# A change to a kernel

A Trainium2 kernel in raw Bass. Each change is traced through the code before it is run; then its result is given, and at the end why.

## The inputs

From the reference program:

~~~python
kernel_name = 'mk_xattn_seq_d2_seqx_r8_39a634'
~~~

The reference program's inputs, by name, type and shape:

~~~text
x: float32 [16, 64, 256]
ctx_2048: float32 [16, 64, 256]
mask_BxS2_bf1: bool [16, 64]
L0_xattn_w_qk: float32 [64, 64]
L0_xattn_w_v: float32 [64, 64]
L0_xattn_b_v: float32 [64]
L0_xattn_w_t: float32 [64, 64]
L0_xattn_b_t: float32 [64]
L1_xattn_ln1_w: float32 [256]
L1_xattn_ln1_b: float32 [256]
L1_xattn_q_w: float32 [256, 256]
L1_xattn_q_b: float32 [256]
L1_xattn_k_w: float32 [256, 256]
L1_xattn_k_b: float32 [256]
L1_xattn_v_w: float32 [256, 256]
L1_xattn_v_b: float32 [256]
L1_xattn_cproj_w: float32 [256, 256]
L1_xattn_cproj_b: float32 [256]
L1_xattn_ln2_w: float32 [256]
L1_xattn_ln2_b: float32 [256]
L1_xattn_fc_w: float32 [256, 1024]
L1_xattn_fc_b: float32 [1024]
L1_xattn_proj_w: float32 [1024, 256]
L1_xattn_proj_b: float32 [256]
~~~

## The kernel

This version passes the check below. Parts that the changes do not touch are left out, as marked.

~~~python
from contextlib import ExitStack
import concourse.bass as bass
from concourse import mybir
F32 = mybir.dt.float32
F32R = mybir.dt.float32r
U8 = mybir.dt.uint8
BF16 = mybir.dt.bfloat16
ALU = mybir.AluOpType
ACT = mybir.ActivationFunctionType
AX = mybir.AxisListType
P = 128
BANK = 512
EXP_LN_SET = 6
MASKED = -3.3895313892515355e38
LN_EPS = 1e-5
COLSUM_EPS = 1e-7
LN1_W, LN1_B, Q_B, K_B, V_B, LN2_W, LN2_B = range(0, 14, 2)
FC_B = 14
L0_BV, L0_BT = 22, 23
VEC_ROWS = 24
def xattn_two_layers(nc, A, out):
    B, C, D = A["x"].shape
    H = 16
    HD = D // H
    FF = A["L1_xattn_fc_w"].shape[1]
    N = B // 2
    HALVES = 2
    NH = N // HALVES
    TOK = NH * P
    G = D // P
    J = P // (2 * HD)
    HP = G * J
    M = FF // P
    SCALE = float(HD) ** -0.5
    W = BANK
    WPARTS = 2 * G * FF // W
    with ExitStack() as ctx:
        def sb(name, shape, dt=F32):
            return ctx.enter_context(nc.sbuf_tensor(name, shape, dt))
        def sem(name):
            return ctx.enter_context(nc.semaphore(name))
        wqk = sb("wqk", [C, C])
        wv0 = sb("wv0", [C, C])
        wt0 = sb("wt0", [C, C])
        gram = sb("gram", [P, C])
        wtT = sb("wtT", [P, C])
        wtvT = sb("wtvT", [P, P])
        bv_cols = sb("bv_cols", [P, P])
        wtbv = sb("wtbv", [P, C])
        ident = sb("ident", [P, P])
        ones = sb("ones", [P, P])
        vec0_rows = sb("vec0_rows", [VEC_ROWS - L0_BV, P])
        vec_rows = sb("vec_rows", [L0_BV, P])
        vec = sb("vec", [P, VEC_ROWS])
        parity = sb("parity", [P, 2])
        keys_b = sb("keys_b", [P, G, 2])
        half_power = sb("half_power", [P, 1])
        wq = sb("wq", [P, G, D])
        wk = sb("wk", [P, G, D])
        wv = sb("wv", [P, G, D])
        wc = sb("wc", [P, G, D])
        wstage = sb("wstage", [P, 2, W])
# ... lines 63 to 69 left out
        select = sb("select", [P, 2, C], BF16)
        rows = sb("rows", [P, N, D])
        ys = sb("ys", [P, N, D])
        keys = sb("keys", [P, G, 2, N * P])
        vals = sb("vals", [P, N, 2, HP, 2 * HD])
        gx = sb("gx", [P, 2, D])
        uext = sb("uext", [P, 2, 2, 3 * C])
        us = sb("us", [P, 2, 2, 2, P])
        att = sb("att", [P, 2, 2, 2, D])
# ... lines 79 to 103 left out
        hidT = [sb("hidT_hi", [P, G, N * P], F32R), sb("hidT_lo", [P, G, N * P], F32R)]
        act_ff = ys[:, 0:4, :].rearrange("p (k a) d -> p k (a d)", k=2)
        ff = [sb("ff_hi", [P, M, TOK], F32R), sb("ff_lo", [P, M, TOK], F32R)]
        ctxT = [ff[k][:, 0:G, :] for k in range(2)]
        wk_parts = [ff[k][:, 2:3, :].rearrange("p o (g n) -> p (o g) n", g=G) for k in range(2)]
        wv_parts = [ff[k][:, 3:4, :].rearrange("p o (g n) -> p (o g) n", g=G) for k in range(2)]
        psum = ctx.enter_context(nc.psum_tensor("psum", [P, 8, BANK], F32))
        PROJ0, ENERGY, MIX, WTX, TURN, WARM = 0, 1, 3, 5, 6, 7
        SETUP_WT, SETUP_GRAM, SETUP_WTV, SETUP_VEC0, SETUP_WTBV, SETUP_VEC = 6, 5, 3, 4, 4, 5
        PROBST, HEADS, HIDDEN = 4, 6, 7
        wt_loaded, wqk_loaded, wv0_loaded = sem("wt_loaded"), sem("wqk_loaded"), sem("wv0_loaded")
        vec0_loaded, vec_loaded = sem("vec0_loaded"), sem("vec_loaded")
        x_loaded = [sem(f"x_loaded{i}") for i in range(3)]
        y_loaded = [sem(f"y_loaded{i}") for i in range(3)]
        w_loaded = {k: sem("w_loaded_" + k) for k in ("k", "v", "q", "c", "cb", "pb", "mask")}
        part_loaded = [sem("part_loaded0"), sem("part_loaded1")]
        diag_zeroed, ones_ready, ident_ready, zeros_ready, vals_zeroed, neg_bt_ready = map(sem, (
            "diag_zeroed", "ones_ready", "ident_ready", "zeros_ready", "vals_zeroed", "neg_bt_ready"))
        vec0_turned, vec0_ready, vec_turned, vec_ready, wt_turned, wt_ready = map(sem, (
            "vec0_turned", "vec0_ready", "vec_turned", "vec_ready", "wt_turned", "wt_ready"))
        bv_ready, gram_made, gram_ready, wtv_made, wtv_ready, wtbv_made, wtbv_ready = map(sem, (
            "bv_ready", "gram_made", "gram_ready", "wtv_made", "wtv_ready", "wtbv_made", "wtbv_ready"))
        mask_ready, mask_zeroed, is_row_ready, select_ready, parity_ready, keys_b_ready, stored = map(sem, (
            "mask_ready", "mask_zeroed", "is_row_ready", "select_ready", "parity_ready", "keys_b_ready",
                                                                   "stored"))
        S = {k: sem(k) for k in (
            "part_hi part_lo wk_hi wk_lo wv_hi wv_lo ctx_turned ctx_ready ctx_lo keys_made keys_ready values_made values_ready "
            "gx_made u_made gx_ready u_ready energy_made energy_max energy_exp rowsum_inv scaled_u mixed wtx_made colsum_ln "
            "colsum_inv mix_normed relu_in x_plus x1_ready x1_stats x1_meanvar x1_vareps x1_rstd x1_normed x1_turned "
            "x1t_ready queries_made queries_ready x1_plus_bias scores_made scores_max scores_shifted "
            "probs_exp probs_sum probs_inv probs_ready probs_turned probst_ready heads_made heads_ready attn_made "
            "hidden_ready hid_stats hid_meanvar hid_vareps hid_rstd hid_shift hid_normed hid_turned hidf_ready hid_hi hid_lo "
            "hid_plus_bias fc_made gelu_ready ff_hi ff_lo mlp_made out_ready").split()}
        def wait(eng, name, count):
            if count > 0:
                eng.wait_ge(S[name], count)
        def bank(n):
            return psum[:, n, :]
        def halfbank(n, k):
            return psum[:, n, k * D:(k + 1) * D]
        def col(i):
            return vec[:, i:i + 1]
        def pairs(t, a, b):
            return t[2 * a:2 * b].rearrange("(n e) c m -> (e c) n m", e=2)
        LOADS = [(0, 1), (1, NH), (NH, N)]
        def landed(eng, sems, n):
            for (a, b), s in zip(LOADS, sems):
                if a <= n < b:
                    eng.wait_ge(s, 2 * 16 if sems is y_loaded else 16)
        def rows_of(e):
            return slice(e * C, (e + 1) * C)
        def part(c):
            if c < WPARTS // 2:
                g, b = c * W // FF, c % (FF // W)
                return wstage[:, c % 2, :], wfc[0][:, g, b * W:(b + 1) * W], wfc[1][:, g, b * W:(b + 1) * W]
            m = (c - WPARTS // 2) * (W // D)
            return (wstage[:, c % 2, :].rearrange("p (m n) -> p m n", n=D), wpj[0][:, m:m + W // D, :],
                    wpj[1][:, m:m + W // D, :])
        HEAD_HALVES = [slice(0, H // 2), slice(H // 2, H)]
        scores_ps = psum[:, 0:J, 0:G * P]
        probsT_ps = psum[:, PROBST:PROBST + 2, :].rearrange("p a (b t) -> p (a b) t", t=P)
        GROUPS = [(0, 4, 0), (4, 2, 0), (6, 2, 2)]
        CTX_BANK, KEYS_BANK = [6, 7, 5, 6], [7, 7, 6, 5]
        VALUES_BANK, QUERIES_BANK = [4, 7, 7, 5], [4, 7, 6, 4]
        FC_BANK = [7, 6, 2, 4, 1, 3, 0, 2, 4, 0, 3, 1, 2, 4, 0, 3, 3, 2, 4, 2, 3, 0, 1, 3]
        PROJECT_BANK = [5, 4, 5, 7, 0, 4, 5, 0]
        def group_of(n):
            return next((k, g) for k, g in enumerate(GROUPS) if g[0] <= n < g[0] + g[1])
        def pairs_before(k):
            at, end = GROUPS[k][2], GROUPS[k][2] + GROUPS[k][1]
            return max([f + min(n, end - a) for f, n, a in GROUPS[:k] if a < end and at < a + n], default=0)
        block = ctx.enter_context(nc.Block())
        def load_vec(eng, layer, name, at, done):
            v = A[f"L{layer}_xattn_" + name]
            if layer == 0:
                dst = vec0_rows[at - L0_BV:at - L0_BV + 1, :].rearrange("r (e c) -> r e c", e=2)
                src = v.rearrange("(r o c) -> r o c", r=1, o=1).broadcast_to([1, 2, C])
            else:
                dst, src = vec_rows[at:at + v.shape[0] // P, :], v.rearrange("(r p) -> r p", p=P)
            eng.dma_start(dst, src).then_inc(done, 16)
        def load_once(eng, name, w, done):
            eng.dma_start(w[:], A["L0_xattn_" + name][:, :]).then_inc(done, 16)
        def load_weight(eng, name, w, s):
            eng.dma_start(w[:], A["L1_xattn_" + name].rearrange("(g p) n -> p g n", p=P)).then_inc(w_loaded[s], 16)
        def load_pairs(eng, name, dst, sems, i):
            a, b = LOADS[i]
            eng.dma_start(dst[:, a:b, :], pairs(A[name], a, b)).then_inc(sems[i], 16)
        def load_swapped(eng, i):
            a, b = LOADS[i]
            for e in range(2):
                eng.dma_start(ys[rows_of(1 - e), a:b, :], A["ctx_2048"][2 * a:2 * b].rearrange(
                    "(n e) c m -> e c n m", e=2)[e]).then_inc(y_loaded[i], 16)
        @block.sync
        def _(sp):
            load_once(sp, "w_qk", wqk, wqk_loaded)
            load_once(sp, "w_t", wt0, wt_loaded)
            load_once(sp, "w_v", wv0, wv0_loaded)
            load_pairs(sp, "x", rows, x_loaded, 1)
            load_swapped(sp, 1)
            load_weight(sp, "k_w", wk, "k")
            load_weight(sp, "v_w", wv, "v")
            load_swapped(sp, 2)
            load_pairs(sp, "x", rows, x_loaded, 2)
            for name, at in (("ln1_w", LN1_W), ("ln1_b", LN1_B), ("q_b", Q_B), ("k_b", K_B), ("v_b", V_B),
                             ("ln2_w", LN2_W), ("ln2_b", LN2_B), ("fc_b", FC_B)):
                load_vec(sp, 1, name, at, vec_loaded)
            load_weight(sp, "q_w", wq, "q")
            sp.wait_ge(mask_zeroed, 1)
            for j in range(J):
                sp.dma_start(mask8[32 * j:32 * j + 2, :, :], A["mask_BxS2_bf1"].rearrange(
                    "(n e) k -> e n k", e=2)).then_inc(w_loaded["mask"], 16)
            load_weight(sp, "cproj_w", wc, "c")
            fc = A["L1_xattn_fc_w"].rearrange("(g p) (b n) -> p g b n", p=P, n=W)
            pj = A["L1_xattn_proj_w"].rearrange("(m p) n -> p m n", p=P)
            for c in range(WPARTS):
                wait(sp, "part_lo", c - 1)
                if c < WPARTS // 2:
                    sp.dma_start(wstage[:, c % 2, :], fc[:, c * W // FF, c % (FF // W), :]).then_inc(part_loaded[c % 2], 16)
                else:
                    m = (c - WPARTS // 2) * (W // D)
                    sp.dma_start(wstage[:, c % 2, :].rearrange("p (m n) -> p m n", n=D),
                                 pj[:, m:m + W // D, :]).then_inc(part_loaded[c % 2], 16)
            for n in range(N):
                wait(sp, "out_ready", n + 1)
                sp.dma_start(pairs(out, n, n + 1), rows[:, n:n + 1, :]).then_inc(stored, 16)
            sp.wait_ge(stored, N * 16)
        @block.gpsimd
        def _(pool):
            pool.memset(ones[:], 1.0).then_inc(ones_ready, 1)
            pool.wait_ge(ones_ready, 1)
            pool.affine_select(out=ident[:], in_=ones[:], compare_op=ALU.is_equal, fill=0.0, base=0,
                               pattern=[[-1, P]], channel_multiplier=1).then_inc(ident_ready, 1)
            load_vec(pool, 0, "b_v", L0_BV, vec0_loaded)
            load_vec(pool, 0, "b_t", L0_BT, vec0_loaded)
            pool.memset(uext[:], 1.0).then_inc(zeros_ready, 1)
            pool.memset(half_power[:], -0.5).then_inc(zeros_ready, 1)
            pool.memset(mask8[:], 0).then_inc(mask_zeroed, 1)
            pool.wait_ge(zeros_ready, 2)
            pool.wait_ge(mask_zeroed, 1)
            def inverse_std(name, n):
# ... lines 244 to 250 left out
            def x1_inverse_std(n):
                inverse_std("x1", n)
            def hidden_norm(n):
                inverse_std("hid", n)
                wait(pool, "hid_rstd", n + 1)
                pool.tensor_scalar(shift[:, n % 2, :], mv["hid"][:, n % 2, 0:1], rstd["hid"][:, n % 2, :], -1.0, ALU.mult,
                                   ALU.mult).then_inc(S["hid_shift"], 1)
            def weight_low(s):
                wait(pool, f"w{s}_hi", 1)
                src, parts = (wk, wk_parts) if s == "k" else (wv, wv_parts)
                pool.tensor_tensor(parts[1], src[:], parts[0].bitcast(F32), ALU.subtract).then_inc(S[f"w{s}_lo"], 1)
            def low_part(c):
                wait(pool, "part_hi", c + 1)
                src, hi, lo = part(c)
                pool.tensor_tensor(lo, src, hi.bitcast(F32), ALU.subtract).then_inc(S["part_lo"], 1)
            def scale_u(n, e):
                wait(pool, "rowsum_inv", 2 * n + e + 1)
                if e == 0:
                    wait(pool, "u_ready", n + 1)
                wait(pool, "mixed", 2 * (n - 2) + e + 1)
                for j in range(2):
# ... lines 272 to 274 left out
            def load_biases():
                for name, w, s in (("cproj_b", cproj_b, "cb"), ("proj_b", proj_b, "pb")):
                    src = A["L1_xattn_" + name].rearrange("(o d) -> o d", o=1).broadcast_to([P, D])
                    pool.dma_start(w[:], src).then_inc(w_loaded[s], 16)
            def x_plus_bias(n):
                landed(pool, x_loaded, n)
                if n == 0:
                    pool.wait_ge(vec0_ready, 1)
                wait(pool, "x1_ready", n - 1)
                pool.tensor_scalar(xplus[:, n % 2, :], rows[:, n, :], col(L0_BT), 1.0, ALU.add,
                                   ALU.mult).then_inc(S["x_plus"], 1)
            def x1_plus_bias(n):
                if n == 0:
                    pool.wait_ge(w_loaded["cb"], 16)
                    pool.wait_ge(w_loaded["pb"], 16)
                wait(pool, "x1_normed", n + 1)
                pool.tensor_tensor(rows[:, n, :], rows[:, n, :], cproj_b[:], ALU.add).then_inc(S["x1_plus_bias"], 1)
            def probs_normed(n, i):
                wait(pool, "probs_inv", 2 * n + i + 1)
                half = probs[:, n % 2, i * BANK:(i + 1) * BANK].rearrange("p (h k) -> p h k", k=C)
                pool.tensor_tensor(half, half, pinv[:, n % 2, HEAD_HALVES[i]].unsqueeze(2).broadcast_to([P, H // 2, C]),
                                   ALU.mult).then_inc(S["probs_ready"], 1)
            def hidden_plus_bias(n):
                wait(pool, "hid_normed", n + 1)
                pool.tensor_tensor(rows[:, n, :], rows[:, n, :], proj_b[:], ALU.add).then_inc(S["hid_plus_bias"], 1)
            def hidden_low(n):
                wait(pool, "hid_hi", n + 1)
                cols = slice(n * P, (n + 1) * P)
                pool.tensor_tensor(hidT[1][:, :, cols], hidf[:], hidT[0][:, :, cols].bitcast(F32),
                                   ALU.subtract).then_inc(S["hid_lo"], 1)
# ... lines 305 to 322 left out
        def _(act):
            load_pairs(act, "x", rows, x_loaded, 0)
            load_swapped(act, 0)
            def identity(dst, src, bias, scale, done):
                act.activation(dst, src, ACT.Identity, bias=bias, scale=scale).then_inc(S[done], 1)
            act.add_instruction(mybir.InstLoadActFuncSet(name=nc.get_next_instruction_name(),
                                                         act_func_set_id=EXP_LN_SET, ins=[], outs=[]))
            act.wait_ge(ones_ready, 1)
            for n in range(0, N, NH):
                act.activation(vals[:, n:n + NH].rearrange("p n e h (a d) -> p (n e h a) d", a=1),
                               ones[:, 0:1].unsqueeze(1).broadcast_to([P, NH * 2 * HP, 2 * HD]), ACT.Identity,
                               scale=0.0).then_inc(vals_zeroed, 1)
            def evict_ctx(h, i):
                wait(act, "ctx_turned", 2 * h + i + 1)
                if i == 0:
                    wait(act, "values_made", 2 * h)
                    wait(act, "keys_made", 2 * h)
                act.copy(ctxT[0][:, :, 2 * i * P:2 * (i + 1) * P].rearrange("p g (a t) -> p a g t", a=2),
                         bank(CTX_BANK[2 * h + i]).rearrange("p (a g t) -> p a g t", a=2, g=G)).then_inc(S["ctx_ready"], 1)
            def evict_keys(h, i):
                wait(act, "keys_made", 2 * h + i + 1)
                if h == i == 0:
                    act.wait_ge(keys_b_ready, G)
                for a in range(2):
                    identity(keys[:, i, a, h * TOK:(h + 1) * TOK], bank(KEYS_BANK[2 * h + i]), keys_b[:, i, a:a + 1],
                             parity[:, a:a + 1], "keys_ready")
            def evict_values(h, i):
                wait(act, "values_made", 2 * h + i + 1)
                if h == i == 0:
                    act.wait_ge(vals_zeroed, 2)
                n = NH * h + 2 * i
                for e in range(2):
# ... lines 355 to 359 left out
            def evict_queries(h, g):
                wait(act, "queries_made", G * h + g + 1)
                identity(queries[:, g, h * TOK:(h + 1) * TOK], bank(QUERIES_BANK[2 * h + g]), col(Q_B + g), 1.0,
                         "queries_ready")
            def energy_exp(n, e):
                wait(act, "energy_max", 2 * n + e + 1)
                if e == 0:
                    wait(act, "mixed", 2 * (n - 1))
                for j in range(2):
                    act.activation(att[:, n % 2, e, j, :], halfbank(ENERGY + e, j), ACT.Exp,
                                   bias=nmax[:, n % 2, e, j:j + 1],
                                   accum_out=rsum[:, n % 2, e, j:j + 1]).then_inc(S["energy_exp"], 1)
            def colsum_inv(n):
                wait(act, "mixed", 2 * n + 2)
                wait(act, "colsum_inv", n)
                act.activation(csln[:], halfbank(MIX + n % 2, 1), ACT.Ln, bias=COLSUM_EPS).then_inc(S["colsum_ln"], 1)
                wait(act, "colsum_ln", n + 1)
                wait(act, "mix_normed", n)
                act.activation(csinv[:], csln[:], ACT.Exp, scale=-1.0).then_inc(S["colsum_inv"], 1)
            def norm_weight(n):
# ... lines 380 to 382 left out
                if n == 0:
                    act.wait_ge(vec_ready, 1)
                for g in range(G):
                    identity(x1T[:, g, (n % NH) * P:(n % NH + 1) * P], psum[:, TURN, g * P:(g + 1) * P],
                             col(LN1_B + g), col(LN1_W + g), "x1t_ready")
            def probs_exp(n, i):
                wait(act, "scores_shifted", 2 * n + i + 1)
                half = probs[:, n % 2, i * BANK:(i + 1) * BANK]
                act.activation(half, half, ACT.Exp, scale=SCALE).then_inc(S["probs_exp"], 1)
            def probs_turned(n, k):
                wait(act, "probs_turned", 2 * n + k + 1)
                if k == 0:
                    wait(act, "heads_made", n)
                half = prT[:, k * HP // 2:(k + 1) * HP // 2, :]
                act.copy(half.rearrange("p a t -> p (a t)"), bank(PROBST + k)).then_inc(S["probst_ready"], 1)
            def heads_bias(n):
                wait(act, "heads_made", n + 1)
                wait(act, "attn_made", n)
                for g in range(G):
                    identity(hdT[:, g, :], psum[:, HEADS, g * P:(g + 1) * P], col(V_B + g), 1.0, "heads_ready")
            def hidden_normed(n):
                wait(act, "hid_shift", n + 1)
                wait(act, "hid_turned", n - 1)
                act.activation(hn[:, n % 2, :], rows[:, n, :], ACT.Identity, bias=shift[:, n % 2, :],
                               scale=rstd["hid"][:, n % 2, :]).then_inc(S["hid_normed"], 1)
            def hidden_weight(n):
                wait(act, "hid_turned", n + 1)
                wait(act, "hid_lo", n)
                for g in range(G):
                    identity(hidf[:, g, :], psum[:, HIDDEN, g * P:(g + 1) * P], col(LN2_B + g), col(LN2_W + g),
                             "hidf_ready")
            def hidden_high(n):
                wait(act, "hidf_ready", 2 * n + 2)
                act.copy(hidT[0][:, :, n * P:(n + 1) * P], hidf[:]).then_inc(S["hid_hi"], 1)
            def gelu(k):
                wait(act, "fc_made", k + 1)
                wait(act, "ff_lo", k - 1)
                width = GROUPS[k // M][1] * P
                act.activation(act_ff[:, k % 2, 0:width], psum[:, FC_BANK[k], 0:width], ACT.Gelu_apprx_tanh,
                               bias=col(FC_B + k % M)).then_inc(S["gelu_ready"], 1)
            energy_exp(0, 0); energy_exp(0, 1); energy_exp(1, 0); energy_exp(1, 1); colsum_inv(0)
            energy_exp(2, 0); energy_exp(2, 1); evict_ctx(0, 0); evict_ctx(0, 1); colsum_inv(1)
            energy_exp(3, 0); energy_exp(3, 1); colsum_inv(2); energy_exp(4, 0); energy_exp(4, 1); colsum_inv(3)
            energy_exp(5, 0); energy_exp(5, 1); colsum_inv(4); norm_weight(0); evict_keys(0, 0); norm_weight(1)
            energy_exp(6, 0); energy_exp(6, 1); colsum_inv(5); norm_weight(2); norm_weight(3); evict_keys(0, 1)
            colsum_inv(6); energy_exp(7, 0); evict_queries(0, 0); energy_exp(7, 1); evict_queries(0, 1)
            norm_weight(4); evict_values(0, 0); norm_weight(5); evict_ctx(1, 0); evict_ctx(1, 1)
            probs_exp(0, 0); probs_exp(0, 1); colsum_inv(7); evict_values(0, 1); evict_keys(1, 0)
# ... lines 431 to 433 left out
            probs_turned(1, 1); evict_values(1, 0); heads_bias(1); probs_turned(2, 0); hidden_normed(0)
            probs_exp(4, 0); probs_turned(2, 1); probs_exp(4, 1); hidden_weight(0); heads_bias(2)
            hidden_high(0); probs_turned(3, 0); probs_turned(3, 1); hidden_normed(1); probs_exp(5, 0)
            probs_exp(5, 1); heads_bias(3); probs_turned(4, 0); hidden_weight(1); probs_turned(4, 1)
            hidden_high(1); hidden_normed(2); heads_bias(4); probs_exp(6, 0); probs_turned(5, 0)
            hidden_weight(2); probs_turned(5, 1); hidden_normed(3); hidden_high(2); heads_bias(5)
            hidden_weight(3); hidden_high(3); probs_exp(6, 1); evict_values(1, 1); probs_exp(7, 0)
            probs_exp(7, 1); probs_turned(6, 0); hidden_normed(4); gelu(0); gelu(1); hidden_weight(4)
            probs_turned(6, 1); gelu(2); hidden_normed(5); hidden_high(4); gelu(3); gelu(4); heads_bias(6)
            hidden_weight(5); gelu(5); hidden_high(5); probs_turned(7, 0); gelu(6); gelu(7); probs_turned(7, 1)
            gelu(8); hidden_normed(6); gelu(9); heads_bias(7); gelu(10); gelu(11); gelu(12); hidden_weight(6)
            hidden_normed(7); hidden_high(6); hidden_weight(7); gelu(13); gelu(14); hidden_high(7); gelu(15)
            gelu(16); gelu(17); gelu(18); gelu(19); gelu(20); gelu(21); gelu(22); gelu(23)
        @block.vector
        def _(dve):
            dve.memset(wtvT[:], 0.0).then_inc(diag_zeroed, 1)
            dve.wait_ge(ident_ready, 1)
            dve.tensor_reduce(parity[:], ident[:].rearrange("p (j a d) -> p a j d", a=2, d=HD), AX.XY,
                              ALU.add).then_inc(parity_ready, 1)
            dve.tensor_reduce(is_row[:], ident[:].rearrange("p (j r) -> p r j", r=32)[:, 0:2, :], AX.X,
                              ALU.add).then_inc(is_row_ready, 1)
            dve.wait_ge(is_row_ready, 1)
            dve.tensor_copy(select[:], is_row[:].unsqueeze(2).broadcast_to([P, 2, C])).then_inc(select_ready, 1)
            dve.wait_ge(diag_zeroed, 1)
            def evict_gram():
                dve.wait_ge(gram_made, 1)
                dve.tensor_copy(gram[:], psum[:, SETUP_GRAM, 0:C]).then_inc(gram_ready, 1)
            def evict_wt():
                dve.wait_ge(wt_turned, 1)
                dve.tensor_copy(wtT[:], psum[:, SETUP_WT, 0:C]).then_inc(wt_ready, 1)
            def evict_wtv():
                dve.wait_ge(wtv_made, 1)
                for e in range(2):
                    r = rows_of(e)
                    dve.tensor_copy(wtvT[r, r], psum[r, SETUP_WTV, 0:C]).then_inc(wtv_ready, 1)
            def evict_vec0():
                dve.wait_ge(vec0_turned, 1)
                dve.tensor_copy(vec[:, L0_BV:VEC_ROWS], psum[:, SETUP_VEC0, 0:VEC_ROWS - L0_BV]).then_inc(vec0_ready, 1)
                dve.wait_ge(vec0_ready, 1)
                dve.tensor_scalar(bv_cols[:], ones[:], col(L0_BV), None, ALU.mult).then_inc(bv_ready, 1)
                dve.tensor_scalar(neg_bt[:], col(L0_BT), -1.0, None, ALU.mult).then_inc(neg_bt_ready, 1)
                dve.wait_ge(neg_bt_ready, 1)
            def mean_var(name, n):
                dve.bn_stats(stats[name][:, n % 2, :], rows[:, n, :]).then_inc(S[name + "_stats"], 1)
                wait(dve, name + "_stats", n + 1)
                dve.bn_aggr(mv[name][:, n % 2, :], stats[name][:, n % 2, :]).then_inc(S[name + "_meanvar"], 1)
            def x1_mean_var(n):
                wait(dve, "x1_ready", n + 1)
                wait(dve, "x1_normed", n - 1)
                mean_var("x1", n)
            def evict_wtbv():
                dve.wait_ge(wtbv_made, 1)
                dve.tensor_copy(wtbv[:], psum[:, SETUP_WTBV, 0:C]).then_inc(wtbv_ready, 1)
            def evict_vec():
                dve.wait_ge(vec_turned, 1)
                dve.tensor_copy(vec[:, 0:L0_BV], psum[:, SETUP_VEC, 0:L0_BV]).then_inc(vec_ready, 1)
            def key_biases():
                dve.wait_ge(parity_ready, 1)
                dve.wait_ge(vec_ready, 1)
                for g in range(G):
                    dve.tensor_scalar(keys_b[:, g, :], parity[:], col(K_B + g), None,
                                      ALU.mult).then_inc(keys_b_ready, 1)
            def mask_rows():
                dve.wait_ge(w_loaded["mask"], 16 * J)
                dve.tensor_scalar(maskrow[:], mask8[:], -1.0, -MASKED, ALU.add,
                                  ALU.mult).then_inc(mask_ready, 1)
            def evict_gx(n):
                wait(dve, "gx_made" if n == 0 else "u_made", n + 1)
                dve.tensor_copy(gx[:, n % 2, :], halfbank(PROJ0, 0)).then_inc(S["gx_ready"], 1)
            def evict_u(n):
                wait(dve, "u_made", n + 1)
                wait(dve, "scaled_u", 4 * (n - 1))
                if n == 0:
                    dve.wait_ge(wtbv_ready, 1)
                    dve.wait_ge(zeros_ready, 2)
                dst = uext[:, n % 2, :, :].rearrange("p j (b c) -> p j b c", b=3)[:, :, 0:3:2, :]
                dve.tensor_tensor(dst, halfbank(PROJ0, 1).rearrange("p (j b c) -> p j b c", j=2, b=2),
                                  wtbv[:].rearrange("p (j b c) -> p j b c", j=1, b=1)
                                  .broadcast_to([P, 2, 2, C]), ALU.add).then_inc(S["u_ready"], 1)
            def energy_max(n, e):
                wait(dve, "energy_made", 2 * n + e + 1)
                dve.tensor_reduce(nmax[:, n % 2, e, :], bank(ENERGY + e).rearrange("p (j m) -> p j m", j=2),
                                  AX.X, ALU.max, negate=True).then_inc(S["energy_max"], 1)
            def rowsum_inv(n, e):
                wait(dve, "energy_exp", 2 * (2 * n + e + 1))
                dve.reciprocal(rinv[:, n % 2, e, :], rsum[:, n % 2, e, :]).then_inc(S["rowsum_inv"], 1)
            def mix_normed(n):
                wait(dve, "colsum_inv", n + 1)
                wait(dve, "relu_in", n)
                dve.tensor_tensor(mixn[:], halfbank(MIX + n % 2, 0), csinv[:], ALU.mult).then_inc(S["mix_normed"], 1)
            def relu_in(n):
                wait(dve, "mix_normed", n + 1)
                wait(dve, "wtx_made", n + 1)
                wait(dve, "x1_ready", n - 1)
                dve.tensor_tensor(rin[:, n % 2, :], halfbank(WTX, 0), mixn[:],
                                  ALU.subtract).then_inc(S["relu_in"], 1)
            def residual(n):
                wait(dve, "x_plus", n + 1)
                wait(dve, "relu_in", n + 1)
                dve.scalar_tensor_tensor(rows[:, n, :], rin[:, n % 2, :], neg_bt[:], xplus[:, n % 2, :], ALU.max,
                                         ALU.add).then_inc(S["x1_ready"], 1)
            def x1_norm(n):
                wait(dve, "x1_rstd", n + 1)
                wait(dve, "x1_turned", n - 1)
                dve.tensor_scalar(xn[:, n % 2, :], rows[:, n, :], mv["x1"][:, n % 2, 0:1], rstd["x1"][:, n % 2, :],
                                  ALU.subtract, ALU.mult).then_inc(S["x1_normed"], 1)
            def scores_max(n):
                wait(dve, "scores_made", n + 1)
                dve.tensor_reduce(smax[:].rearrange("p (j i) -> p j i", j=J),
                                  scores_ps.rearrange("p j (i k) -> p j i k", k=C), AX.X,
                                  ALU.max).then_inc(S["scores_max"], 1)
            def scores_shifted(n, i):
# ... lines 546 to 549 left out
                dve.tensor_tensor(probs[:, n % 2, i * BANK:(i + 1) * BANK].rearrange("p (j i k) -> p j i k", j=2, k=C),
                                  scores_ps[:, 2 * i:2 * i + 2].rearrange("p j (i k) -> p j i k", k=C),
                                  smax[:, k].rearrange("p (j i) -> p j i", j=2).unsqueeze(3)
                                  .broadcast_to([P, 2, H // J, C]),
                                  ALU.subtract).then_inc(S["scores_shifted"], 1)
            def sum_of_probs(n, i):
                wait(dve, "probs_exp", 2 * n + i + 1)
                wait(dve, "probs_inv", 2 * (n - 2) + i + 1)
                half = probs[:, n % 2, i * BANK:(i + 1) * BANK].rearrange("p (h k) -> p h k", k=C)
                dve.tensor_reduce(psums[:, n % 2, HEAD_HALVES[i]], half, AX.X, ALU.add).then_inc(S["probs_sum"], 1)
            def inverse_of_sum(n, i):
                wait(dve, "probs_sum", 2 * n + i + 1)
                wait(dve, "probs_ready", 2 * (n - 2) + i + 1)
                dve.reciprocal(pinv[:, n % 2, HEAD_HALVES[i]],
                               psums[:, n % 2, HEAD_HALVES[i]]).then_inc(S["probs_inv"], 1)
            def hidden(n):
                wait(dve, "attn_made", n + 1)
                wait(dve, "x1_plus_bias", n + 1)
                dve.tensor_tensor(rows[:, n, :], halfbank(HEADS, 0), rows[:, n, :],
                                  ALU.add).then_inc(S["hidden_ready"], 1)
            def hidden_mean_var(n):
                wait(dve, "hidden_ready", n + 1)
                wait(dve, "hid_normed", n - 1)
                mean_var("hid", n)
# ... lines 574 to 580 left out
            def weight_high(s):
                dve.wait_ge(w_loaded[s], 16)
                src, parts = (wk, wk_parts) if s == "k" else (wv, wv_parts)
                dve.tensor_copy(parts[0], src[:]).then_inc(S[f"w{s}_hi"], 1)
            def high_part(c):
                dve.wait_ge(part_loaded[c % 2], 16 * (c // 2 + 1))
                src, hi, lo = part(c)
                dve.tensor_copy(hi, src).then_inc(S["part_hi"], 1)
# ... lines 589 to 598 left out
            def result(n):
                wait(dve, "mlp_made", n + 1)
                wait(dve, "hid_plus_bias", n + 1)
                dve.tensor_tensor(rows[:, n, :], halfbank(PROJECT_BANK[n], 0), rows[:, n, :],
                                  ALU.add).then_inc(S["out_ready"], 1)
            evict_gram(); evict_wt(); evict_gx(0); evict_vec0(); evict_wtv(); energy_max(0, 0); evict_wtbv()
            evict_u(0); energy_max(0, 1); weight_high("k"); rowsum_inv(0, 0); evict_gx(1); rowsum_inv(0, 1)
# ... lines 606 to 642 left out
        def _(pe):
            def mm(dst, lhsT, rhs, start=True, stop=True):
                return pe.matmul(dst, lhsT, rhs, start=start, stop=stop)
            pe.wait_ge(ones_ready, 1)
            def keep_warm(k):
                for _ in range(k):
                    mm(psum[:, WARM, 0:P], ones[:], ones[:])
            def make_gram():
                pe.wait_ge(wqk_loaded, 16)
                for e in range(2):
                    ins = mm(psum[rows_of(e), SETUP_GRAM, 0:C], wqk[:], wqk[:])
                ins.then_inc(gram_made, 1)
            def turn_wt():
                pe.wait_ge(ident_ready, 1)
                pe.wait_ge(wt_loaded, 16)
                for e in range(2):
                    ins = mm(psum[rows_of(e), SETUP_WT, 0:C], wt0[:], ident[0:C, 0:C])
                ins.then_inc(wt_turned, 1)
            def make_wtv():
                pe.wait_ge(wv0_loaded, 16)
                pe.wait_ge(wt_ready, 1)
                for e in range(2):
                    ins = mm(psum[rows_of(e), SETUP_WTV, 0:C], wv0[:], wtT[0:C, :])
                ins.then_inc(wtv_made, 1)
            def turn_vec0():
                pe.wait_ge(vec0_loaded, 2 * 16)
                pe.transpose(psum[:, SETUP_VEC0, 0:VEC_ROWS - L0_BV], vec0_rows[:],
                             ident[0:VEC_ROWS - L0_BV, 0:VEC_ROWS - L0_BV]).then_inc(vec0_turned, 1)
            def make_wtbv():
                pe.wait_ge(bv_ready, 1)
                mm(psum[:, SETUP_WTBV, 0:C], bv_cols[0:C, :], wtT[0:C, :]).then_inc(wtbv_made, 1)
            def turn_vec():
                pe.wait_ge(vec_loaded, 8 * 16)
                pe.transpose(psum[:, SETUP_VEC, 0:L0_BV], vec_rows[:],
                             ident[0:L0_BV, 0:L0_BV]).then_inc(vec_turned, 1)
            def make_gx(n):
                if n == 0:
                    pe.wait_ge(gram_ready, 1)
                landed(pe, x_loaded, n)
                for e in range(2):
                    ins = mm(psum[rows_of(1 - e), PROJ0, 0:D], gram[rows_of(e), :], rows[rows_of(e), n, :])
                ins.then_inc(S["gx_made"], 1)
            def make_u(n):
                if n == 0:
                    pe.wait_ge(wtv_ready, 2)
                for j in range(2):
                    ins = mm(psum[:, PROJ0, D + j * P:D + (j + 1) * P], rows[:, n, j * P:(j + 1) * P], wtvT[:])
                ins.then_inc(S["u_made"], 1)
            def proj(n):
                make_gx(n)
                make_u(n)
            def proj_and_wtx(n, k):
                wtx(k)
                make_gx(n)
                make_u(n)
            def energy(n):
                wait(pe, "gx_ready", n + 1)
                landed(pe, y_loaded, n)
                for j in range(2):
                    for e in range(2):
                        r = rows_of(1 - e)
                        ins = mm(halfbank(ENERGY + e, j), ys[r, n, j * P:(j + 1) * P], gx[r, n % 2, :])
                        if j == 1:
                            ins.then_inc(S["energy_made"], 1)
            def mix(n):
                wait(pe, "scaled_u", 4 * (n + 1))
                for part in range(2):
                    for j in range(2):
                        for e in range(2):
                            cols = rows_of(e ^ part)
                            ins = mm(psum[rows_of(e), MIX + n % 2, part * D:(part + 1) * D], us[:, n % 2, e, j, cols],
                                     att[:, n % 2, e, j, :], j == 0, j == 1)
                            if j == part == 1:
                                ins.then_inc(S["mixed"], 1)
            def wtx(n):
                if n == 0:
                    pe.wait_ge(wt_ready, 1)
                landed(pe, x_loaded, n)
                for e in range(2):
                    ins = mm(psum[rows_of(e), WTX, 0:D], wtT[rows_of(e), :], rows[rows_of(e), n, :])
                ins.then_inc(S["wtx_made"], 1)
            def turn_x1(n):
                wait(pe, "x1_normed", n + 1)
                for g in range(G):
                    ins = pe.transpose(psum[:, TURN, g * P:(g + 1) * P], xn[:, n % 2, g * P:(g + 1) * P], ident[:])
                ins.then_inc(S["x1_turned"], 1)
            def turn_ctx(h, i):
                for a in range(2):
                    n = NH * h + 2 * i + a
                    landed(pe, y_loaded, n)
                    for g in range(G):
                        ins = pe.transpose(psum[:, CTX_BANK[2 * h + i], a * D + g * P:a * D + (g + 1) * P],
                                           ys[:, n, g * P:(g + 1) * P], ident[:])
                ins.then_inc(S["ctx_turned"], 1)
            def make_keys(h, i):
                wait(pe, "wk_lo", 1)
                wait(pe, "ctx_lo", 2 * (h + 1))
                for c in range(G):
                    for a, b in ((0, 0), (0, 1), (1, 0)):
                        ins = mm(bank(KEYS_BANK[2 * h + i]), wk_parts[a][:, c, i * P:(i + 1) * P], ctxT[b][:, c, :],
                                 c == 0 and a + b == 0, c == G - 1 and a == 1)
                ins.then_inc(S["keys_made"], 1)
# ... lines 745 to 754 left out
            def make_queries(h, g):
                pe.wait_ge(w_loaded["q"], 16)
                wait(pe, "x1t_ready", 2 * NH * (h + 1))
                for c in range(G):
                    ins = mm(bank(QUERIES_BANK[2 * h + g]), wq[:, c, g * P:(g + 1) * P], x1T[:, c, :], c == 0, c == G - 1)
                ins.then_inc(S["queries_made"], 1)
# ... lines 761 to 778 left out
            def turn_probs(n, i):
                wait(pe, "probs_ready", 2 * n + i + 1)
                for k in range(i * HP // 2, (i + 1) * HP // 2):
                    ins = pe.transpose(probsT_ps[:, k, :], probs[:, n % 2, k * P:(k + 1) * P], ident[:])
                ins.then_inc(S["probs_turned"], 1)
            def heads(n):
                wait(pe, "probst_ready", 2 * (n + 1))
                wait(pe, "values_ready", 4 * (n // 2 + 1))
                for e in range(2):
                    for g in range(G):
                        for j in range(J):
                            ins = mm(psum[32 * j:32 * (j + 1), HEADS, g * P + e * C:g * P + (e + 1) * C],
                                     vals[:, n, 1 - e, g * J + j, :], prT[:, j * G + g, e * C:(e + 1) * C])
                ins.then_inc(S["heads_made"], 1)
            def cproj(n):
                if n == 0:
                    pe.wait_ge(w_loaded["c"], 16)
                wait(pe, "heads_ready", 2 * (n + 1))
                for c in range(G):
                    ins = mm(halfbank(HEADS, 0), hdT[:, c, :], wc[:, c, :], c == 0, c == G - 1)
                ins.then_inc(S["attn_made"], 1)
            def turn_hidden(n):
                wait(pe, "hid_normed", n + 1)
                for g in range(G):
                    ins = pe.transpose(psum[:, HIDDEN, g * P:(g + 1) * P], hn[:, n % 2, g * P:(g + 1) * P], ident[:])
                ins.then_inc(S["hid_turned"], 1)
            def fc(k):
# ... lines 806 to 809 left out
                for c in range(G):
                    for a, b in ((0, 0), (0, 1), (1, 0)):
                        ins = mm(psum[:, FC_BANK[k], 0:count * P], wfc[a][:, c, i * P:(i + 1) * P],
                                 hidT[b][:, c, first * P:(first + count) * P], c == 0 and a + b == 0,
                                 c == G - 1 and (a, b) == (1, 0))
                ins.then_inc(S["fc_made"], 1)
            def project(n):
                k, (first, count, at) = group_of(n)
                cols = slice((at + n - first) * P, (at + n - first + 1) * P)
                if n == 0:
                    wait(pe, "part_lo", WPARTS)
                for m in range(M):
                    if n == first:
                        wait(pe, "ff_lo", M * k + m + 1)
                    for a, b in ((0, 0), (0, 1), (1, 0)):
                        ins = mm(halfbank(PROJECT_BANK[n], 0), ff[a][:, m, cols], wpj[b][:, m, :],
                                 m == 0 and a + b == 0, m == M - 1 and (a, b) == (1, 0))
                ins.then_inc(S["mlp_made"], 1)
            keep_warm(6); make_gram(); keep_warm(1); turn_wt(); make_gx(0); keep_warm(1); make_wtv()
            pe.wait_ge(gram_ready, 1); turn_vec0(); energy(0); pe.wait_ge(bv_ready, 1); make_wtbv()
            wait(pe, "gx_ready", 1); make_u(0); pe.wait_ge(wt_ready, 1); turn_ctx(0, 0); wait(pe, "u_ready", 1)
            proj(1); turn_ctx(0, 1); wait(pe, "energy_exp", 4); energy(1); wait(pe, "u_ready", 2); proj(2)
            pe.wait_ge(wtv_ready, 2); mix(0); wait(pe, "energy_exp", 8); energy(2); wait(pe, "u_ready", 3)
            proj_and_wtx(3, 0); pe.wait_ge(wtbv_ready, 1); mix(1); wait(pe, "relu_in", 1)
            wait(pe, "u_ready", 4); proj_and_wtx(4, 1); wait(pe, "energy_exp", 12); energy(3)
            wait(pe, "ctx_lo", 2); make_keys(0, 0); wait(pe, "mix_normed", 1); mix(2); wait(pe, "relu_in", 2)
            wait(pe, "energy_exp", 16); energy(4); wait(pe, "u_ready", 5); proj_and_wtx(5, 2)
            wait(pe, "mix_normed", 2); mix(3); wait(pe, "relu_in", 3); turn_x1(0); wait(pe, "energy_exp", 20)
            energy(5); wait(pe, "u_ready", 6); proj_and_wtx(6, 3); wait(pe, "mix_normed", 3); mix(4)
            wait(pe, "relu_in", 4); turn_vec(); wait(pe, "energy_exp", 24); energy(6); pe.wait_ge(vec_ready, 1)
            wait(pe, "u_ready", 7); proj_and_wtx(7, 4); wait(pe, "x1t_ready", 2); turn_x1(1)
            wait(pe, "mix_normed", 4); mix(5); wait(pe, "keys_ready", 2); make_keys(0, 1)
            wait(pe, "x1t_ready", 4); turn_x1(2); wait(pe, "relu_in", 5); wtx(5); wait(pe, "energy_exp", 28)
            energy(7); wait(pe, "x1t_ready", 6); turn_x1(3); wait(pe, "mix_normed", 5); mix(6)
            wait(pe, "mix_normed", 6); make_queries(0, 0); wait(pe, "relu_in", 6); wtx(6)
            wait(pe, "x1t_ready", 8); turn_x1(4); wait(pe, "keys_ready", 4); make_queries(0, 1)
            wait(pe, "queries_ready", 1); make_values(0, 0); wait(pe, "u_ready", 8); wait(pe, "energy_exp", 32)
            wait(pe, "mix_normed", 7); scores(0); wait(pe, "x1t_ready", 10); turn_x1(5)
            wait(pe, "queries_ready", 2); make_values(0, 1); wait(pe, "relu_in", 7); turn_ctx(1, 0)
            wait(pe, "x1t_ready", 12); turn_ctx(1, 1); wait(pe, "values_ready", 4); mix(7)
            wait(pe, "scores_shifted", 2); scores(1); wait(pe, "ctx_lo", 4); make_keys(1, 0); wtx(7)
            wait(pe, "mix_normed", 8); turn_probs(0, 0); wait(pe, "values_ready", 8); make_values(1, 0)
            wait(pe, "keys_ready", 6); turn_x1(6); wait(pe, "relu_in", 8); turn_probs(0, 1)
            wait(pe, "scores_shifted", 4); scores(2); wait(pe, "x1t_ready", 14); turn_x1(7)
            wait(pe, "probst_ready", 2); make_keys(1, 1); wait(pe, "x1t_ready", 16); heads(0); turn_probs(1, 0)
            wait(pe, "scores_shifted", 6); scores(3); wait(pe, "heads_ready", 2); make_queries(1, 0)
            wait(pe, "keys_ready", 8); turn_probs(1, 1); wait(pe, "probst_ready", 3); make_queries(1, 1)
            wait(pe, "queries_ready", 3); cproj(0); wait(pe, "scores_shifted", 8); scores(4)
# ... lines 858 to 884 left out
_OUT = ((16, 64, 256), "float32")
def kernel(**inputs):
# ... lines 887 to 892 left out
    for name, a in inputs.items():
# ... lines 894 to 897 left out
        aps[name] = nc.dram_tensor(f"in_{name}_dram", a.shape, _mybir.dt.from_np(a.dtype), kind="ExternalInput").ap()
    out = nc.dram_tensor("out_0_dram", _OUT[0], _mybir.dt.from_np(_np.dtype(_OUT[1])), kind="ExternalOutput").ap()
# ... lines 900 to 903 left out
~~~

## The check

Each version is built for the chip and then run in the instruction-level simulator with its race detector on. The run must end, and the outputs must be finite and agree with the reference within bounds. A version can fail by a data race, a semaphore race, a deadlock, NaN or inf, wrong values, a read of memory that it has not written, or a refusal by the build. The simulator fills memory that was never written with NaN and refuses most reads of bytes that still belong to an earlier tile.

## Change 1, to the kernel above

~~~diff
--- before.py
+++ after.py
@@ -44,7 +44,7 @@
         wt0 = sb("wt0", [C, C])
         gram = sb("gram", [P, C])
         wtT = sb("wtT", [P, C])
-        wtvT = sb("wtvT", [P, P])
+        wtvT = sb("wtvT", [P, C])
         bv_cols = sb("bv_cols", [P, P])
         wtbv = sb("wtbv", [P, C])
         ident = sb("ident", [P, P])
@@ -117,8 +117,8 @@
         y_loaded = [sem(f"y_loaded{i}") for i in range(3)]
         w_loaded = {k: sem("w_loaded_" + k) for k in ("k", "v", "q", "c", "cb", "pb", "mask")}
         part_loaded = [sem("part_loaded0"), sem("part_loaded1")]
-        diag_zeroed, ones_ready, ident_ready, zeros_ready, vals_zeroed, neg_bt_ready = map(sem, (
-            "diag_zeroed", "ones_ready", "ident_ready", "zeros_ready", "vals_zeroed", "neg_bt_ready"))
+        ones_ready, ident_ready, zeros_ready, vals_zeroed, neg_bt_ready = map(sem, (
+            "ones_ready", "ident_ready", "zeros_ready", "vals_zeroed", "neg_bt_ready"))
         vec0_turned, vec0_ready, vec_turned, vec_ready, wt_turned, wt_ready = map(sem, (
             "vec0_turned", "vec0_ready", "vec_turned", "vec_ready", "wt_turned", "wt_ready"))
         bv_ready, gram_made, gram_ready, wtv_made, wtv_ready, wtbv_made, wtbv_ready = map(sem, (
@@ -446,7 +446,6 @@
             gelu(16); gelu(17); gelu(18); gelu(19); gelu(20); gelu(21); gelu(22); gelu(23)
         @block.vector
         def _(dve):
-            dve.memset(wtvT[:], 0.0).then_inc(diag_zeroed, 1)
             dve.wait_ge(ident_ready, 1)
             dve.tensor_reduce(parity[:], ident[:].rearrange("p (j a d) -> p a j d", a=2, d=HD), AX.XY,
                               ALU.add).then_inc(parity_ready, 1)
@@ -454,7 +453,6 @@
                               ALU.add).then_inc(is_row_ready, 1)
             dve.wait_ge(is_row_ready, 1)
             dve.tensor_copy(select[:], is_row[:].unsqueeze(2).broadcast_to([P, 2, C])).then_inc(select_ready, 1)
-            dve.wait_ge(diag_zeroed, 1)
             def evict_gram():
                 dve.wait_ge(gram_made, 1)
                 dve.tensor_copy(gram[:], psum[:, SETUP_GRAM, 0:C]).then_inc(gram_ready, 1)
@@ -463,9 +461,7 @@
                 dve.tensor_copy(wtT[:], psum[:, SETUP_WT, 0:C]).then_inc(wt_ready, 1)
             def evict_wtv():
                 dve.wait_ge(wtv_made, 1)
-                for e in range(2):
-                    r = rows_of(e)
-                    dve.tensor_copy(wtvT[r, r], psum[r, SETUP_WTV, 0:C]).then_inc(wtv_ready, 1)
+                dve.tensor_copy(wtvT[:], psum[:, SETUP_WTV, 0:C]).then_inc(wtv_ready, 1)
             def evict_vec0():
                 dve.wait_ge(vec0_turned, 1)
                 dve.tensor_copy(vec[:, L0_BV:VEC_ROWS], psum[:, SETUP_VEC0, 0:VEC_ROWS - L0_BV]).then_inc(vec0_ready, 1)
@@ -498,7 +494,7 @@
                 dve.tensor_scalar(maskrow[:], mask8[:], -1.0, -MASKED, ALU.add,
                                   ALU.mult).then_inc(mask_ready, 1)
             def evict_gx(n):
-                wait(dve, "gx_made" if n == 0 else "u_made", n + 1)
+                wait(dve, "gx_made", n + 1)
                 dve.tensor_copy(gx[:, n % 2, :], halfbank(PROJ0, 0)).then_inc(S["gx_ready"], 1)
             def evict_u(n):
                 wait(dve, "u_made", n + 1)
@@ -506,10 +502,11 @@
                 if n == 0:
                     dve.wait_ge(wtbv_ready, 1)
                     dve.wait_ge(zeros_ready, 2)
-                dst = uext[:, n % 2, :, :].rearrange("p j (b c) -> p j b c", b=3)[:, :, 0:3:2, :]
-                dve.tensor_tensor(dst, halfbank(PROJ0, 1).rearrange("p (j b c) -> p j b c", j=2, b=2),
-                                  wtbv[:].rearrange("p (j b c) -> p j b c", j=1, b=1)
-                                  .broadcast_to([P, 2, 2, C]), ALU.add).then_inc(S["u_ready"], 1)
+                for e, at in ((0, PROJ0), (1, WTX)):
+                    ins = dve.tensor_tensor(uext[:, n % 2, :, 2 * e * C:(2 * e + 1) * C],
+                                            psum[:, at, D:D + 2 * C].rearrange("p (j c) -> p j c", j=2),
+                                            wtbv[:].unsqueeze(1).broadcast_to([P, 2, C]), ALU.add)
+                ins.then_inc(S["u_ready"], 1)
             def energy_max(n, e):
                 wait(dve, "energy_made", 2 * n + e + 1)
                 dve.tensor_reduce(nmax[:, n % 2, e, :], bank(ENERGY + e).rearrange("p (j m) -> p j m", j=2),
@@ -684,26 +681,32 @@
                 ins.then_inc(S["gx_made"], 1)
             def make_u(n):
                 if n == 0:
-                    pe.wait_ge(wtv_ready, 2)
+                    pe.wait_ge(wtv_ready, 1)
+                landed(pe, x_loaded, n)
                 for j in range(2):
-                    ins = mm(psum[:, PROJ0, D + j * P:D + (j + 1) * P], rows[:, n, j * P:(j + 1) * P], wtvT[:])
+                    for c in range(2):
+                        for e, at in ((0, PROJ0), (1, WTX)):
+                            r = rows_of(e)
+                            ins = mm(psum[rows_of(c), at, D + j * C:D + (j + 1) * C],
+                                     rows[r, n, j * P + c * C:j * P + (c + 1) * C], wtvT[r, :])
                 ins.then_inc(S["u_made"], 1)
-            def proj(n):
+            def quadrants(n, k=None):
+                make_u(n)
+                energy(n - 1)
+                if k is not None:
+                    wtx(k)
                 make_gx(n)
-                make_u(n)
-            def proj_and_wtx(n, k):
-                wtx(k)
-                make_gx(n)
-                make_u(n)
             def energy(n):
                 wait(pe, "gx_ready", n + 1)
                 landed(pe, y_loaded, n)
                 for j in range(2):
-                    for e in range(2):
-                        r = rows_of(1 - e)
-                        ins = mm(halfbank(ENERGY + e, j), ys[r, n, j * P:(j + 1) * P], gx[r, n % 2, :])
-                        if j == 1:
-                            ins.then_inc(S["energy_made"], 1)
+                    for c in range(2):
+                        for e in range(2):
+                            r = rows_of(1 - e)
+                            ins = mm(psum[rows_of(c), ENERGY + e, j * D:(j + 1) * D],
+                                     ys[r, n, j * P + c * C:j * P + (c + 1) * C], gx[r, n % 2, :])
+                            if j == c == 1:
+                                ins.then_inc(S["energy_made"], 1)
             def mix(n):
                 wait(pe, "scaled_u", 4 * (n + 1))
                 for part in range(2):
@@ -827,19 +830,18 @@
                 ins.then_inc(S["mlp_made"], 1)
             keep_warm(6); make_gram(); keep_warm(1); turn_wt(); make_gx(0); keep_warm(1); make_wtv()
             pe.wait_ge(gram_ready, 1); turn_vec0(); energy(0); pe.wait_ge(bv_ready, 1); make_wtbv()
-            wait(pe, "gx_ready", 1); make_u(0); pe.wait_ge(wt_ready, 1); turn_ctx(0, 0); wait(pe, "u_ready", 1)
-            proj(1); turn_ctx(0, 1); wait(pe, "energy_exp", 4); energy(1); wait(pe, "u_ready", 2); proj(2)
-            pe.wait_ge(wtv_ready, 2); mix(0); wait(pe, "energy_exp", 8); energy(2); wait(pe, "u_ready", 3)
-            proj_and_wtx(3, 0); pe.wait_ge(wtbv_ready, 1); mix(1); wait(pe, "relu_in", 1)
-            wait(pe, "u_ready", 4); proj_and_wtx(4, 1); wait(pe, "energy_exp", 12); energy(3)
+            wait(pe, "gx_ready", 1); make_u(0); pe.wait_ge(wtbv_ready, 1); wait(pe, "u_ready", 1); make_u(1)
+            turn_ctx(0, 0); make_gx(1); turn_ctx(0, 1); wait(pe, "energy_exp", 4); wait(pe, "u_ready", 2)
+            quadrants(2); mix(0); wait(pe, "energy_exp", 8); wait(pe, "u_ready", 3); quadrants(3, 0); mix(1)
+            wait(pe, "relu_in", 1); wait(pe, "u_ready", 4); wait(pe, "energy_exp", 12); quadrants(4, 1)
             wait(pe, "ctx_lo", 2); make_keys(0, 0); wait(pe, "mix_normed", 1); mix(2); wait(pe, "relu_in", 2)
-            wait(pe, "energy_exp", 16); energy(4); wait(pe, "u_ready", 5); proj_and_wtx(5, 2)
+            wait(pe, "energy_exp", 16); wait(pe, "u_ready", 5); quadrants(5, 2)
             wait(pe, "mix_normed", 2); mix(3); wait(pe, "relu_in", 3); turn_x1(0); wait(pe, "energy_exp", 20)
-            energy(5); wait(pe, "u_ready", 6); proj_and_wtx(6, 3); wait(pe, "mix_normed", 3); mix(4)
-            wait(pe, "relu_in", 4); turn_vec(); wait(pe, "energy_exp", 24); energy(6); pe.wait_ge(vec_ready, 1)
-            wait(pe, "u_ready", 7); proj_and_wtx(7, 4); wait(pe, "x1t_ready", 2); turn_x1(1)
+            wait(pe, "u_ready", 6); quadrants(6, 3); wait(pe, "mix_normed", 3); mix(4)
+            wait(pe, "relu_in", 4); turn_vec(); wait(pe, "energy_exp", 24); pe.wait_ge(vec_ready, 1)
+            wait(pe, "u_ready", 7); quadrants(7, 4); wait(pe, "x1t_ready", 2); turn_x1(1)
             wait(pe, "mix_normed", 4); mix(5); wait(pe, "keys_ready", 2); make_keys(0, 1)
-            wait(pe, "x1t_ready", 4); turn_x1(2); wait(pe, "relu_in", 5); wtx(5); wait(pe, "energy_exp", 28)
+            wait(pe, "x1t_ready", 4); turn_x1(2); wait(pe, "u_ready", 8); wait(pe, "relu_in", 5); wtx(5); wait(pe, "energy_exp", 28)
             energy(7); wait(pe, "x1t_ready", 6); turn_x1(3); wait(pe, "mix_normed", 5); mix(6)
             wait(pe, "mix_normed", 6); make_queries(0, 0); wait(pe, "relu_in", 6); wtx(6)
             wait(pe, "x1t_ready", 8); turn_x1(4); wait(pe, "keys_ready", 4); make_queries(0, 1)
~~~

### Trace

1. Hunks in order.
- `wtvT` shrinks from [P, P] to [P, C].
- `diag_zeroed` goes, with its memset and its wait.
- `evict_wtv` becomes one copy with one increment.
- `evict_gx` waits on `gx_made` for every n.
- `evict_u` becomes two `tensor_tensor`, from PROJ0 (bank 0) and WTX (bank 5), with one increment on the second.
- `make_u` becomes eight 64x64 matmuls into columns 256:384 of banks 0 and 5.
- `quadrants` replaces `proj` and `proj_and_wtx`; `energy` splits into column halves.
- The PE schedule is reordered, and `u_ready` 8 is added before `wtx(5)`.

2. Shapes, with C=64, D=256, P=128, N=8. Formerly `rows[:, n, jP..].T @ wtvT` with a block-diagonal `wtvT` gave [128 m, (b c)], where b was the batch half. Now half e uses `rows[r, n, ...]` and `wtvT[r, :]`, K=64, and output partitions `rows_of(c)` hold m = 64c..64c+63. For j=1, c=1 the lhsT columns are 192:256 and the output is `psum[64:128, at, 320:384]`. `evict_u` reads 256:384 as (j c) into `uext[:, n%2, :, 2eC:(2e+1)C]`, which is 0:64 for e=0 and 128:192 for e=1. The former `0:3:2` selected the same blocks. `wtbv` [P, C] is broadcast over j. The values agree.

3. Does `wtvT` still need zeros? It is [128, 64], and the single copy from `psum[:, SETUP_WTV, 0:C]` fills all of it; `make_wtv` wrote both partition halves of that source. Nothing reads an unwritten byte. `make_u(0)` waits `wtv_ready` 1, which one increment meets. The dropped `wtv_ready` 2 before `mix(0)` guarded bank 3; PE has already passed `wtv_ready` in `make_u(0)`. The dropped `wtbv_ready` before `mix(1)` (bank 4) is now waited before `make_u(1)`. The dropped `wt_ready` before `turn_ctx(0, 0)` (bank 6) is covered by the one in `make_wtv`.

4. Row tiles in one bank: `make_u` alternates e=0 (partitions 0-63) into bank 0 and e=1 (64-127) into bank 5, so concurrent row tiles never share a bank. `energy` likewise sends e=0 to bank 1 and e=1 to bank 2; different c are different column tiles. At the seams, `energy(n-1)` stands between `make_u(n)` and the next writes of banks 5 and 0. No matmul here accumulates, so start flags that clear a bank's bits harm nothing: the Trainium skill says on its PSUM page that data stay.

5. `energy_made`: the increment is at j=c=1, once for e=0 and then once for e=1, two per n as before. Each follows all four matmuls of its bank, and PE matmuls complete in program order by the skill's TensorE page. Bank 1 can be read while PE finishes bank 2. Reuse: `quadrants(2)` holds `energy(1)` after `energy_exp` 4; `quadrants(5, 2)` holds `energy(4)` after 16; `quadrants(7, 4)` holds `energy(6)` after 24. All match 4n.

6. Bank 0: can DVE read upper PROJ0 for `evict_u(n)` while `make_gx(n)` writes the lower half? `u_made` now precedes `make_gx(n)`, so its count alone does not prevent it. For n=1 the printed DVE order has `evict_u(0)`, then `evict_gx(1)`, with `evict_u(1)` not yet issued. `evict_gx(1)` waits `gx_made` 2, so `evict_u(1)` comes after `make_gx(1)` has finished. For n=2..7 the protection is the same if `evict_gx(n)` stands before `evict_u(n)`; those DVE lines are left out. The next writer, `make_u(n+1)`, waits `u_ready` n+1, and DVE has then finished both reads.

7. Bank 5 between `relu_in` and `make_u`. `quadrants(3, 0)` writes upper bank 5 and then `wtx(0)`; `relu_in(0)` reads. `quadrants(4, 1)` comes after `relu_in` 1 and `u_ready` 4; `quadrants(5, 2)` after `relu_in` 2 and `u_ready` 5; `quadrants(6, 3)` after 3 and 6; `quadrants(7, 4)` after 4 and 7. `wtx(5)` now comes after `u_ready` 8 and `relu_in` 5, so `evict_u(7)` is out of bank 5. `turn_ctx(1, 0)`, which also uses bank 5, comes after `u_ready` 8 and `relu_in` 7. `make_gram`'s use of bank 5 ended with `gram_ready`.

8. `turn_vec` also writes bank 5, columns 0:22, after `relu_in` 4 and before the `u_ready` 7 wait. Can `evict_u(6)` still be reading bank 5? `u_made` 7 and `wtx_made` 4 both come from `quadrants(6, 3)`. `relu_in(3)` is a DVE instruction, so if `evict_u(6)` precedes it in the DVE queue, `relu_in` 4 closes this; otherwise it is a PE write against a DVE read in one bank. The deciding DVE lines are left out, so this remains a risk rather than a finding.

9. Deadlock. At the start: PE waits `wtbv_ready`, then `u_ready` 1. DVE has `energy_max(0, 0)`, fed by `energy(0)` already issued, then `evict_wtbv`, `evict_u(0)`: no cycle. Then DVE reaches `evict_gx(1)`; PE passes `make_u(1)`, `turn_ctx(0, 0)`, `make_gx(1)` without needing more from DVE. Next PE waits `energy_exp` 4 and `u_ready` 2 before `energy(1)`. Formerly `energy(1)` came before the `u_ready` 2 wait. If DVE placed `energy_max(1, 0)` ahead of `evict_u(1)`, both would stop. The printed DVE run ends at `rowsum_inv(0, 1)`; the rest is left out. The same dependence holds for n up to 7, now that `u_ready` 8 precedes `energy(7)`. Nothing printed shows a cycle.

10. Two `tensor_tensor` with one increment: the skill says the VectorE queue is strict FIFO, so the last increment covers the first write and the first PSUM read. Neither reads the other's output. Each takes one PSUM and one SBUF tensor, within the one-PSUM-input limit. `uext` reuse keeps its `scaled_u` 4(n-1) wait; Pool reads after `u_ready`.

11. `gx` slots: `evict_gx(2)` overwrites slot 0, read by `energy(0)`. It waits `gx_made` 3, and `make_gx(2)` follows `energy(0)` and `energy(1)` on PE. For n=7, `make_gx(7)` follows `energy(5)`. Ordered. `rows[:, n]` is overwritten by `residual(n)` after `relu_in` n+1, hence after `wtx(n)`, which follows `make_u(n)`. `make_u(1)` reads x before `make_gx(1)`; the added `landed` covers the load.

12. Weighing. Nothing printed fails. The riskiest new access is the read of bank 5 in `evict_u`; `wait(pe, "u_ready", ...)` before `make_u(1)`, before every `quadrants` and before `wtx(5)` closes it, apart from `turn_vec` and from `wtx(k)` inside `quadrants(n, k)` against `evict_u(n)`, which rest on unseen DVE order. A deadlock or a bank race from that order is the remaining danger. The forecast is a pass.

Verdict before the run: it passes the check (chance of passing: 69 in 100).

### Result

The version failed with a data race.

~~~text
PsumBankConflict: PSUM bank conflict (core 0): PE WRITE(psum) and the earlier PE WRITE(psum) both use PSUM bank 0, partitions 0-31, and nothing orders them: the earlier instruction is PE instruction #39 and engine PE is only synchronized with PE instructions through #34. PSUM collision: two Tensor Engine matmuls from different row tiles (stationary operands at SBUF partitions 0 and 64, tiling mode 64x64) write the same PSUM bank quadrant (partitions 0-63 and 0-63) without ordering. The PE array runs different row tiles of one tiling mode concurrently; on trn2 this is NRT error 1004 (PSUM_COLLISION) at 4 or more fp32 columns per matmul and silently wrong sums at 1-2 columns.
Prior Instruction I-1526 :  PE Matmult out=[dt.float32@psum_set+320:[[4096, 64], [1, 64]]] in=[dt.float32@wtvT_set:[[64, 64], [1, 64]], dt.float32@rows_set+384:[[2048, 64], [1, 64]]] start_tensor_calc=True stop_tensor_calc=True tile_size=(64, 64) tile_position=(0, 0) 
Current Instruction I-1538 :  PE Matmult out=[dt.float32@psum_set:[[4096, 64], [1, 256]]] in=[dt.float32@rows_set+131328:[[2048, 64], [1, 256]], dt.float32@gram_set+4096:[[64, 64], [1, 64]]] start_tensor_calc=True stop_tensor_calc=True tile_size=(64, 64) tile_position=(64, 0)  update:S[gx_made]++1
~~~

## Trying a fix

The message pairs two PE writes of bank 0, partitions 0-63. I-1526 is `make_u(1)`, j=1, c=0, e=0: `rows_set+384` is 256+128, on row tile 0. I-1538 is `make_gx(1)`, e=1: `rows_set+131328` is 64*2048+256, on row tile 64. The change put `make_u(1)` before `make_gx(1)` and split it into 64x64 row tiles; only `turn_ctx(0, 0)` stands between, and issue order does not separate row tiles. `quadrants` has the same slip in bank 0 and also in bank 5, where `make_u` with e=1 meets `wtx(k)` with e=0. `energy(n - 1)` waits for nothing from `make_u(n)`. PE must wait for `u_made` n+1 before `wtx` and `make_gx`. A wait only inside `make_gx` would come after `wtx`, so `quadrants` and the schedule are patched.

~~~diff
--- before.py
+++ after.py
@@ -694,4 +694,5 @@
                 make_u(n)
                 energy(n - 1)
+                wait(pe, "u_made", n + 1)
                 if k is not None:
                     wtx(k)
@@ -832,5 +833,6 @@
             pe.wait_ge(gram_ready, 1); turn_vec0(); energy(0); pe.wait_ge(bv_ready, 1); make_wtbv()
             wait(pe, "gx_ready", 1); make_u(0); pe.wait_ge(wtbv_ready, 1); wait(pe, "u_ready", 1); make_u(1)
-            turn_ctx(0, 0); make_gx(1); turn_ctx(0, 1); wait(pe, "energy_exp", 4); wait(pe, "u_ready", 2)
+            turn_ctx(0, 0); wait(pe, "u_made", 2); make_gx(1); turn_ctx(0, 1); wait(pe, "energy_exp", 4)
+            wait(pe, "u_ready", 2)
             quadrants(2); mix(0); wait(pe, "energy_exp", 8); wait(pe, "u_ready", 3); quadrants(3, 0); mix(1)
             wait(pe, "relu_in", 1); wait(pe, "u_ready", 4); wait(pe, "energy_exp", 12); quadrants(4, 1)
~~~

The last matmul of `make_u(n)` brings `u_made` to n+1, so each wait covers all eight matmuls and cannot block on later work. The next increment is issued after the wait, so the counts stay exact. The reverse seams hold by `u_ready` and `relu_in`, provided `evict_gx(n)` precedes `evict_u(n)` on DVE, which is likely. What remains is the left-out DVE order: a bank race at `turn_vec`, or a deadlock around `energy_max` and `evict_u`. Chance of passing: 77 in 100.

The patched version failed with a data race.

~~~text
PsumBankConflict: PSUM bank conflict (core 0): PE WRITE(psum) and the earlier DVE READ(psum) both use PSUM bank 5, partitions 0-31, and nothing orders them: the earlier instruction is DVE instruction #77 and engine PE is only synchronized with DVE instructions through #75. Two engines may not access one 2048-byte PSUM bank within the same 32-partition quadrant at the same time, reads included and whether or not their bytes overlap (here partitions 0-127 on DVE and 0-127 on PE): the bank is one single-ported RAM per partition and the hardware does not arbitrate. On trn2 the NEFF runs to completion and NRT reports TRAINIUM_NC_ERROR_TYPE_PSUM_COLLISION (NRT_EXEC_COMPLETED_WITH_ERR, code 1004), a colliding read can return corrupted data and a colliding Activation or DVE write is mostly dropped; measured for every pairing of a PE write, an Activation read or write and a DVE read or write in one block, clean across quadrants and across banks. Order the two with a semaphore wait, or put them on different banks. (neuron-cc's scheduler fences such pairs, in a pass concourse does not run; Tile
~~~

### A second try, on top of the first

The first fault is gone: the run gets past the row tiles to one they hid. It now names bank 5, a PE write of partitions 0-127 and DVE read #77; the end is cut, without the instruction lines. Step 8 named the likely pair: `turn_vec` writes psum[:, 5, 0:22] while the second `tensor_tensor` of `evict_u(6)`, which the change moved to WTX, reads bank 5. `evict_u` is two instructions, likely #76 and #77, after the `relu_in(3)` that PE waited for. `relu_in` 4 therefore does not cover it, and the `u_ready` 7 wait stands only before `quadrants(7, 4)`. The repair moves that wait ahead of `turn_vec`. Every other printed PE write of bank 5 near an `evict_u` read already has its `u_ready` wait or, likely, `evict_gx` order.

~~~diff
--- before.py
+++ after.py
@@ -841,6 +841,6 @@
             wait(pe, "mix_normed", 2); mix(3); wait(pe, "relu_in", 3); turn_x1(0); wait(pe, "energy_exp", 20)
             wait(pe, "u_ready", 6); quadrants(6, 3); wait(pe, "mix_normed", 3); mix(4)
-            wait(pe, "relu_in", 4); turn_vec(); wait(pe, "energy_exp", 24); pe.wait_ge(vec_ready, 1)
-            wait(pe, "u_ready", 7); quadrants(7, 4); wait(pe, "x1t_ready", 2); turn_x1(1)
+            wait(pe, "relu_in", 4); wait(pe, "u_ready", 7); turn_vec(); wait(pe, "energy_exp", 24); pe.wait_ge(vec_ready, 1)
+            quadrants(7, 4); wait(pe, "x1t_ready", 2); turn_x1(1)
             wait(pe, "mix_normed", 4); mix(5); wait(pe, "keys_ready", 2); make_keys(0, 1)
             wait(pe, "x1t_ready", 4); turn_x1(2); wait(pe, "u_ready", 8); wait(pe, "relu_in", 5); wtx(5); wait(pe, "energy_exp", 28)
~~~

`u_ready` reaches 7 only after both reads of `evict_u(6)`, so `turn_vec` can no longer meet them in bank 5. A deadlock would need `evict_vec` ahead of `evict_u(6)` on DVE, but the message calls the DVE read the earlier one, so it ran without `vec_turned`. The eighth increment needs `make_u(7)`, issued after the wait, so the count is exact. A later fault in the left-out DVE order is the remaining risk. Chance of passing: 82 in 100.

The patched version passed the check.

The pass confirms both cures. With only the `u_ready` 7 wait moved since the second run, it bears out `turn_vec` against `evict_u(6)`, a pair inferred without the DVE order, whose lines are left out; the numbers #76 and #77 stay inferred. It does not prove the `quadrants` wait alone, and the patched version was not run on a chip. The change stays whole; given up is the overlap of `make_u(n)` with `wtx` or `make_gx(n)`, and of `evict_u(6)` with `turn_vec`.

## Why change 1 failed

The rule for the first fault is on the PSUM page: different row tiles may not access one PSUM bank at the same time, and software must synchronise them. Before the change `make_u` used all 128 rows, so it was no 64-row tile beside `make_gx`, and the two `make_gx` halves wrote different partitions.

The second fault falls under the rule for two engines: a PE write and a DVE read may not meet in one bank and quadrant, whichever columns they use. Before the change `evict_u` read bank 0 alone, so `turn_vec` in bank 5 could not meet it.

The transposes of `turn_ctx(0, 0)` stand between the two matmuls of the first pair; whether they keep the tiles apart on a chip was not tested here. The hazard of the rule itself was measured on trn2 (error 1004), and so was that of a PE write against a DVE read.

The trace in hindsight. Step 4 went wrong. It closed row tiles inside `make_u` and inside `energy`, then said of the seams that "`energy(n-1)` stands between `make_u(n)` and the next writes of banks 5 and 0". That took intervening issue order for synchronisation. For n=1 it is also false: only `turn_ctx(0, 0)` stands there.

Step 6 looked at `make_u` and `make_gx` in bank 0 only for DVE reads. Step 12's "Nothing printed fails" is therefore false: both matmuls of the first pair, and the lack of a wait between them, are in the printed lines.

Step 8 left `turn_vec` against `evict_u(6)` open and named the condition that decides it, which the printed lines could not settle. The second run reported a collision in bank 5, and the patched version passed once `wait(pe, "u_ready", 7)` preceded `turn_vec()`. Step 12 was right to keep that as a remaining danger.

To carry over. When a full-height matmul is split into 64-row tiles, list for each PSUM bank and quadrant the row tile of every matmul that writes it, across functions too. Two different row tiles of one tiling mode that write the same bank and quadrant need a wait or an explicit drain between them, since TensorE issue order does not suffice. When the split moves an output to another bank, check the read of it against every other write of that bank as well.
